# A change to a kernel

A Trainium2 kernel in Tile. Each change is traced through the code before it is run; then its result is given, and at the end why.

## The inputs

The reference program's inputs, by name, type and shape:

~~~text
x: float32 [2, 1024, 256]
ctx_1024: float32 [2, 77, 256]
mask_Bx1xS2_if1: int32 [2, 1, 77]
L0_attn_w_attn: float32 [256, 768]
L0_attn_b_attn: float32 [768]
L0_attn_w_proj: float32 [256, 256]
L0_attn_b_proj: float32 [256]
L0_xattn_Wq: float32 [256, 256]
L0_xattn_bq: float32 [256]
L0_xattn_Wk: float32 [256, 256]
L0_xattn_bk: float32 [256]
L0_xattn_Wv: float32 [256, 256]
L0_xattn_bv: float32 [256]
L0_xattn_Wo: float32 [256, 256]
L0_xattn_bo: float32 [256]
L0_ffn_centroids: float32 [8, 256]
L0_ffn_ln_g: float32 [8, 256]
L0_ffn_ln_b: float32 [8, 256]
L0_ffn_w1: float32 [8, 1024, 256]
L0_ffn_b1: float32 [8, 1024]
L0_ffn_w2: float32 [8, 256, 1024]
L0_ffn_b2: float32 [8, 256]
L1_attn_W_qkv: float32 [256, 3072]
L1_attn_b_qkv: float32 [3072]
L1_attn_W_out: float32 [1024, 256]
L1_attn_b_out: float32 [256]
L1_xattn_w_q: float32 [256, 256]
L1_xattn_b_q: float32 [256]
L1_xattn_w_k: float32 [256, 256]
L1_xattn_b_k: float32 [256]
L1_xattn_w_v: float32 [256, 256]
L1_xattn_b_v: float32 [256]
L1_xattn_w_o: float32 [256, 256]
L1_xattn_b_o: float32 [256]
L1_ffn_ln1_w: float32 [256]
L1_ffn_ln2_w: float32 [256]
L1_ffn_wq: float32 [256, 256]
L1_ffn_wk: float32 [256, 256]
L1_ffn_wv: float32 [256, 256]
L1_ffn_wo: float32 [256, 256]
L1_ffn_gate_w: float32 [8, 256]
L1_ffn_w1: float32 [8, 512, 256]
L1_ffn_w2: float32 [8, 256, 512]
L1_ffn_w3: float32 [8, 512, 256]
~~~

## The kernel

This version passes the check below. Parts that the changes do not touch are left out, as marked.

~~~python
from contextlib import ExitStack
import numpy as np
import concourse.bass as bass
import concourse.tile as tile
from concourse import mybir
from concourse.masks import make_identity
F32 = mybir.dt.float32
BF = mybir.dt.bfloat16
HP = mybir.dt.float16
I32 = mybir.dt.int32
I16 = mybir.dt.int16
U32 = mybir.dt.uint32
# ... lines 13 to 17 left out
B, T, C, S2 = 2, 1024, 256, 77
N = B * T
NT = N // 128
EPS = 1e-5
PAUSE = 4000
PUT = (0.05, 0.15)
ARENA = 131072
class Kern:
    def __init__(self, tc, ctx, d):
        self.tc, self.nc, self.d = tc, tc.nc, d
        nc = self.nc
# ... lines 29 to 35 stand in the diff
        self.ident = self.ctile([128, 128], F32, "ident")
        make_identity(nc, self.ident)
        self.ident_bf = self.ctile([128, 128], BF, "ident_bf")
        nc.vector.tensor_copy(self.ident_bf, self.ident)
        self.arena = self.ctile([128, ARENA // 4], F32, "arena")
        self.zero8, self.one8 = d["c_zero"], d["c_one"]
        self.lg = [self.ctile([128, NT, 8], F32, f"lg{i}") for i in range(2)]
        self.top, self.oh = self.ctile([128, 2, NT], F32, "top"), self.ctile([128, 2 * NT, 8], BF, "oh")
        self.first = self.ctile([128, NT, 1], F32, "first")
        self.rev = iota_f(self, self.const, "rev", [128, 1, 8], [[0, 1], [-1, 8]], base=8)
        self.ltri, self.ones = self.ctile([128, 128], BF, "ltri"), self.ctile([128, 128], BF, "ones")
        nc.gpsimd.memset(self.ones, 1.0)
        nc.gpsimd.memset(self.ltri, 1.0)
        nc.gpsimd.affine_select(
            self.ltri, self.ltri, pattern=[[1, 128]], compare_op=ALU.is_ge, fill=0.0, base=-1, channel_multiplier=-1
        )
        self.ce = [self.ctile([128, 16], F32, f"ce{i}") for i in range(2)]
        for c in self.ce:
            nc.gpsimd.memset(c[:, 0:8], 0.0)
        self.cnt = self.ctile([128, 8], I32, "cnt")
        self.posf = self.ctile([128, 2 * NT, 1], F32, "posf")
        self.gate = [self.ctile([128, 2, 8], F32, f"gate{i}") for i in range(2)]
        self.ln2 = self.ctile([128, 2], F32, "ln2")
        self.bo1 = self.ctile([128, C], F32, "bo1")
        park = lambda shape, name: self.dram.tile(shape, HP, tag=name, name=name, bufs=1)
        self.pk_m0, self.pk_m1 = park([8, 128, 8192], "pk_m0"), park([8, 128, 6144], "pk_m1")
        self.pk_qk, self.pk_v = park([128, 8, 2, 2, 256], "pk_qk"), park([128, 2, 2, 1024], "pk_v")
        self.pk_out = park([128, 2, 2048], "pk_out")
        self.pk_x, self.pk_fa = park([128, 3072], "pk_x"), park([128, 2, 2560], "pk_fa")
        self.pk_b12 = park([16, 1280], "pk_b12")
        self.pk_kx = park([128, B * 16 * S2], "pk_kx")
        self.pk_vx = self.dram.tile([S2, B * 512], F32, tag="pk_vx", name="pk_vx", bufs=1)
        self.xd = [self.dram.tile([N, C], F32, tag=f"xd{i}", name=f"xd{i}", bufs=1) for i in range(2)]
    def view(self, at, shape, dt):
# ... lines 70 to 73 left out
        if len(shape) > 2:
            names = "abcde"[: len(shape) - 1]
            v = v.rearrange(f"p ({' '.join(names)}) -> p {' '.join(names)}", **dict(zip(names[1:], shape[2:])))
# ... lines 77 to 91 left out
        return self.const.tile(shape, dt, tag=name, name=name)
    def psum(self, ctx, name, **bufs):
        self.ps = ctx.enter_context(self.tc.tile_pool(name=name, bufs=1, space=PSUM, reuse_waits="tile"))
        self.bufs = bufs
    def pst(self, tag):
        if tag == "misc":
            self.turn += 1
            tag = ("se", "sm")[self.turn % 2] if self.solo else "sm"
        return self.ps.tile([128, 512], F32, tag=tag, name=tag, bufs=self.bufs[tag])
# ... lines 101 to 117 left out
        shape = list(dst[0].shape)
# ... lines 119 to 125 left out
        nc, shape = self.nc, list(src.shape)
# ... lines 127 to 160 left out
    def rsqrt(self, out, v, n):
        nc, sm = self.nc, self.small
        i1 = sm.tile([128, 16], I32, tag="rs_i", name="rs_i")[:, :n]
        t = sm.tile([128, 16], F32, tag="rs_t", name="rs_t")[:, :n]
# ... lines 165 to 170 left out
    def stats(self, src, n):
        nc, sm = self.nc, self.small
        st = sm.tile([128, 8, 6], F32, tag="bn_st", name="bn_st")
        mv = sm.tile([128, 8, 2], F32, tag="bn_mv", name="bn_mv")[:, :n]
# ... lines 175 to 178 left out
    def layernorm(self, src, out):
        nc, sm, n = self.nc, self.small, src.shape[1]
        mv = self.stats(src, n)
        v = sm.tile([128, 8], F32, tag="ln_v", name="ln_v")[:, :n]
        rs = sm.tile([128, 8], F32, tag="ln_rs", name="ln_rs")[:, :n]
# ... lines 184 to 188 left out
    def rmsnorm(self, src, out):
        nc, sm, n = self.nc, self.small, src.shape[1]
        mv = self.stats(src, n)
        v = sm.tile([128, 8], F32, tag="ln_v", name="ln_v")[:, :n]
        rs = sm.tile([128, 8], F32, tag="ln_rs", name="ln_rs")[:, :n]
# ... lines 194 to 198 left out
    def transpose_split(self, xn, hi, lo):
        nc = self.nc
        for kc in range(2):
            ps = self.pst("misc")
            for t in range(4):
                nc.tensor.transpose(ps[:, bass.ts(t, 128)], xn[:, t, bass.ts(kc, 128)], self.ident)
# ... lines 205 to 236 left out
    def put_m(self, m, qst, hp0, nhp, nq=8):
        nc, sm = self.nc, self.small
        w = 2 * nhp * nq
        st = {}
        def tr():
            st["ps"] = self.pst("misc")
            nc.tensor.transpose(st["ps"][:w, 0:128], m()[:, :w], self.ident)
        def put():
            mt = sm.tile([128, 128], HP, tag="mt", name="mt")
# ... lines 246 to 254 left out
    def max_items(self, qst, kst, hp0, qb, causal):
        nc = self.nc
        st = {}
        def piece(hp2, qt, segs, n, slot):
            def f():
# ... lines 260 to 263 left out
                ps = self.pst("sm").rearrange("p (a k) -> p a k", a=len(segs))
# ... lines 265 to 276 left out
        def last():
# ... lines 278 to 289 left out
        return items, [(1, last)] + self.put_m(lambda: st["m1"], qst[:, :, bass.ts(qb, 512)], hp0, 2, 4)
    def exp_items(self, qst, kst, vst, hp0, g, qb, causal, yt, pp, np_):
# ... lines 292 to 294 left out
        def score(j, q0, n, heads):
            def f():
                ps = self.pst("se").rearrange("p (a k) -> p a k", a=len(heads))
# ... lines 298 to 305 left out
                pt = pp.tile([128, 512], F32, tag="p", name="p").rearrange("p (a k) -> p a k", a=len(heads))
# ... lines 307 to 310 left out
        def pv(j, q0, n, nj):
            def f():
                if j == 0:
                    st["o"] = self.pst("acc")
# ... lines 315 to 320 left out
                if j == nj - 1:
                    st["n"] = self.normalise(st["o"], yt[:, g, bass.ts(qb, 512)], np_)
            return (4 * n / 2.4 + 3, f)
        late = []
        nj = 4 * qb + 4 if causal else 8
        for j in range(nj):
            q0 = max(j * 128, qb * 512) if causal else qb * 512
            n = (qb + 1) * 512 - q0
            per = 2 if n <= 256 else 1
            items += [score(j, q0, n, list(range(h, h + per))) for h in range(0, 4, per)]
# ... lines 331 to 337 stand in the diff
        def score(h4):
            def f():
                ps = self.pst("se")[:S2]
                hp, two = 2 * g + h4 // 2, h4 % 2
                nc.tensor.matmul(ps, cx.kx[:, hp, two, b, :], qx[:, hp, :], start=True, stop=True)
                pt = pp.tile([128, 512], F32, tag="p", name="p")[:S2]
                nc.scalar.activation(pt, ps, AF.Exp, **kw)
# ... lines 345 to 351 stand in the diff
                    start=True, stop=True, tile_position=(0, 32 * h4), skip_group_check=True,
                )
            st["n"] = self.normalise(o, yt[:, g, :], np_)
        return [score(h4) for h4 in range(4)] + [(856, pv)], [(1, lambda: st["n"]())]
    def normalise(self, o, y, np_):
        nc = self.nc
        t = np_.tile([128, 16, 32], F32, tag="nt", name="nt")
        rz = np_.tile([128, 16, 1], F32, tag="nz", name="nz")
        w = np_.tile([128, 16, 16], F32, tag="nw", name="nw")
        h = np_.tile([128, 16, 32], HP, tag="nh", name="nh")
        nc.vector.transpose(t.rearrange("p a b -> p (a b)"), o)
        nc.vector.reciprocal(rz, t[:, :, 16:17])
        self.norm.tensor_tensor(w, t[:, :, 0:16], rz.broadcast_to([128, 16, 16]), ALU.mult)
# ... lines 365 to 367 left out
    def outproj16_items(self, yt, w, dst, t0, q):
        nc = self.nc
        whi, wlo = w
        def piece(t2):
            def f():
                ps = self.pst("misc")
                for u in range(2):
                    k = 0
                    for g in range(4):
                        for a in (whi, wlo):
                            nc.tensor.matmul(
                                ps[:, bass.ts(u, 256)], yt[:, g, bass.ts(2 * t2 + u, 128)], a[:, g, :],
# ... lines 380 to 395 left out
def merge(*streams):
    at = []
    for i, (items, a, z) in enumerate(streams):
        total = sum(c for c, _ in items) or 1
        done = 0
        for k, (c, f) in enumerate(items):
            at.append((a + (z - a) * done / total, i, k, f))
            done += c
    for _, _, _, f in sorted(at, key=lambda x: x[:3]):
        f()
def pause(ns):
    return (ns, lambda: None)
def run_attn(K, prep_b, prep_v, prep_u, mx, ex, fin, extra, lag, also=()):
    K.solo = True
    parts, puts = prep_u(0)
    merge((prep_b(0), 0, 0), (parts[: len(parts) // 2] + puts[:1] + parts[len(parts) // 2 :] + puts[1:], 0, 0.5), (prep_v(0), 0.5, 1), *also)
    K.solo = False
    done, old, put = {}, [], []
    for s in range(16 + lag):
# ... lines 415 to 417 left out
        prev, tail = done.pop(s - lag, ([], []))
# ... lines 419 to 437 left out
        merge(*streams)
        old = tail
        if s == 7 + lag:
            merge((old, 0, 0), (fin(0, 0) + fin(0, 1), 0, 0.5), (prep_v(1), 0.5, 1))
            old = []
        if s == 13 + lag:
            merge((old, 0, 0), (fin(1, 0), 0, 1))
            old = []
    return old + fin(1, 1)
class Carve:
    def __init__(self, K, pool, a, c):
        self.K, self.pool, self.a, self.c, self.left = K, pool, a, c, []
    def tile(self, shape, dt, tag, name):
        if tag == "nz":
            return self.K.small.tile(shape, dt, tag="nz", name=name)
        if tag in ("p", "nt") and not (tag == "p" and self.left):
            src = self.a if tag == "p" else self.c
            self.buf = self.pool.tile([128, 2, T], HP, tag=src, name=src, bufs=3).rearrange("p a t -> p (a t)")
            self.left = [self.buf[:, :1024], self.buf[:, 1024:]] if tag == "p" else []
        if tag == "p":
            return self.left.pop(0).bitcast(F32)
# ... lines 459 to 464 stand in the diff
        kb = 1024
        self.qx = [K.view(a, [128, 8, 512], HP) for a in at["qx"]]
        self.xn = K.view(at["xn"], [128, 4, C], F32)
        self.xh = [K.view(at["xh"] + i * 2 * kb, [128, 2, 512], HP) for i in range(2)]
        self.hl = [[K.view(at["hl"] + (2 * c + i) * kb, [128, 512], HP) for i in range(2)] for c in range(2)]
        self.kx, self.vx = K.view(at["kx"], [128, 8, 2, B, S2], HP), K.view(at["vx"], [S2, B, 16, 32], F32)
        self.wq = K.view(at["wq"], [128, 2, 256], HP), K.view(at["wq"] + kb, [128, 2, 256], BF)
# ... lines 472 to 479 stand in the diff
        half = lambda x, n: x.rearrange("p a b -> p (a b)").bitcast(HP)
        nc.sync.dma_start(half(self.wq[0], 512), w[:, 0:512])
        nc.sync.dma_start(half(self.wq[1], 512), w[:, 512:1024])
        nc.sync.dma_start(self.kx.rearrange("p a b c e -> p (a b c e)"), K.pk_kx)
        nc.sync.dma_start(self.vx.rearrange("p a b c -> p (a b c)"), K.pk_vx)
    def load_wo(self):
        for i, a in enumerate(self.wo):
            src = self.K.pk_x[:, 1024 * (i + 1) : 1024 * (i + 2)]
            self.K.nc.sync.dma_start(a.rearrange("p a b -> p (a b)").bitcast(HP), src)
    def fresh(self, i, clear):
        nc, q = self.K.nc, self.qx[i]
        if clear:
            nc.gpsimd.memset(q.rearrange("p a b -> p (a b)").bitcast(F32), 0.0)
        for two in range(2):
            p = 64 * two
            if not clear:
                nc.sync.dma_start(q[p + 32 : p + 33, :, :], self.K.zero8[:, :, :512])
# ... lines 497 to 505 stand in the diff
        def turn():
            K.transpose_split(self.xn, *self.xh)
        def part(c):
            def f():
                hi, lo = self.hl[c]
                ps = K.pst("misc")
                K.proj_fm(ps, self.wq, self.xh, 128 * c, 0)
                nc.scalar.activation(hi, ps, AF.Identity, bias=self.bq[:, c : c + 1])
                nc.vector.scalar_tensor_tensor(lo, ps, self.bq[:, c : c + 1], hi, ALU.add, ALU.subtract)
                K.stack(lambda two: q[:, 4 * c : 4 * c + 4, :], hi, lo, "hhl", "q")
            return (1300, f)
# ... lines 517 to 523 stand in the diff
                if "m" not in st:
                    st["m"] = K.small.tile([128, 2, 8, 4], F32, tag="mxa", name="mxa", bufs=2)
                ps = K.pst("sm")[:, : nh * 2 * S2].rearrange("p (h two k) -> p h two k", two=2, k=S2)
                for hp in range(nh):
                    for two in range(2):
                        nc.tensor.matmul(
                            ps[:, hp, two, :], q[:, h0 + hp, bass.ts(qt, 128)], self.kx[:, h0 + hp, two, b, :],
                            start=True, stop=True,
                        )
                nc.vector.tensor_reduce(
                    st["m"].rearrange("p two h q -> p q h two")[:, qt, h0 : h0 + nh, :], ps, AX.X, ALU.max, negate=True
                )
            return (nh * 2 * 35, f)
        return [piece(qt, h0, nh) for qt in range(4) for h0, nh in ((0, 3), (3, 3), (6, 2))] + K.put_m(
            lambda: st["m"].rearrange("p a b c -> p (a b c)"), q, 0, 8, 4
        )
    def s3(self, hb):
# ... lines 541 to 547 stand in the diff
def context(K, p, kx, vx, at, masked):
    nc, d = K.nc, K.d
    pos, flat = [at], kx.rearrange("p h two b t -> p h two (b t)")
    def tmp(shape, dt):
        v = K.view(pos[0], shape, dt)
        pos[0] += (int(np.prod(shape[1:])) * mybir.dt.size(dt) + 31) // 32 * 32
        return v
    ct, wk, wv = tmp([128, 2, B * S2], F32), tmp([128, 2, 256], F32), tmp([128, 2, 256], F32)
    bk, bv = tmp([128, 2], F32), tmp([S2, 256], F32)
    hl = [[tmp([128, B * S2], HP) for _ in range(2)] for _ in range(2)]
# ... lines 558 to 564 left out
    def load():
        nc.gpsimd.memset(kx.rearrange("p a b c e -> p (a b c e)").bitcast(F32), 0.0)
        for two in range(2):
            nc.gpsimd.memset(flat[64 * two + 32 : 64 * two + 33, :, two, :], 1.0)
        nc.gpsimd.memset(vx[:, :, :, 16:32], 1.0)
# ... lines 570 to 577 left out
    def keys(c):
        def f():
            ps = K.pst("misc")[:, : B * S2]
            for kc in range(2):
                nc.tensor.matmul(ps, wk[:, kc, bass.ts(c, 128)], ct[:, kc, :], start=(kc == 0), stop=(kc == 1))
            hi, lo = hl[c]
# ... lines 584 to 594 left out
    def values(b):
        def f():
            ps = K.pst("misc")[:S2, :256]
            for kc in range(2):
                nc.tensor.matmul(ps, ct[:, kc, b * S2 : (b + 1) * S2], wv[:, kc, :], start=(kc == 0), stop=(kc == 1))
            nc.vector.tensor_tensor(
                vx[:, b, :, 0:16], ps.rearrange("p (h d) -> p h d", d=16), bv.rearrange("p (h d) -> p h d", d=16), ALU.add
# ... lines 602 to 630 left out
def bias_rows(K, stage):
    nc = K.nc
    def part(i):
        def f():
            cols = bass.ts(i, 640)
            bf = stage.tile([128, 1024], F32, tag="raw", name="raw")[:8, :640]
            hl = stage.tile([128, 2048], HP, tag="out", name="out")[:8, :1280]
            bh, bl = hl[:, :640], hl[:, 640:]
# ... lines 639 to 647 left out
        at = 65536 * (1 - i) + 8192 * e + 4096 * q
# ... lines 649 to 653 left out
        at, n = (49152 + 8192 * e, 4096) if i == 0 else (4096 * e, 2048)
# ... lines 655 to 667 left out
def parked_l1(K, stage):
# ... lines 669 to 681 left out
    def fold(i):
        def use(raw):
# ... lines 684 to 686 left out
            ps = K.pst("misc")[:, :C]
# ... lines 688 to 691 left out
    wo = d["L1_attn_W_out"].rearrange("(kc p) f -> p kc f", p=128)
    po = K.pk_out.rearrange("p h (a f) -> p h a f", a=8)
    for i in range(2):
        r = slice(4 * i, 4 * i + 4)
        items.append((1, lambda r=r, i=i: K.park_split(stage, wo[:, r], po[:, 0, r], po[:, 1, r], use=fold(i))))
# ... lines 697 to 704 left out
    for s, nm in enumerate(("wq", "wk", "wv")):
        src = d[p + nm].rearrange("(kc p) f -> p kc f", p=128)
        items.append((1, lambda src=src, s=s: K.park_split(stage, src, f(0, s * 512, 512, 2), f(1, s * 512, 512, 2), ln1)))
    items.append((1, lambda: K.park_split(stage, d[p + "wo"], f(0, 1536, 1024, 4), f(1, 1536, 1024, 4))))
# ... lines 709 to 712 left out
def layer0_attention(K):
    nc, tc, d = K.nc, K.tc, K.d
    kb = 1024
    with ExitStack() as ctx:
        P = lambda name, **kw: ctx.enter_context(tc.tile_pool(name="a0" + name, reuse_waits="tile", **kw))
        K.psum(ctx, "a0ps", se=3, sm=4, acc=1)
        wp, stage = P("w", bufs=1), P("s", bufs=2)
        pp, np_, rp = P("p", bufs=6), P("n", bufs=2), P("r", bufs=2)
        qs, ks = [K.view(a * kb, [128, 4, T], HP) for a in (0, 64)], [K.view(a * kb, [128, 4, 2, T], HP) for a in (8, 72)]
        xn = [K.view((24 + 4 * i) * kb, [128, 4, C], F32) for i in range(2)]
        xhi, xlo = K.view(32 * kb, [128, 2, T], HP), K.view(36 * kb, [128, 2, T], HP)
        vst, yt = K.view(88 * kb, [128, 8, 16, 32], F32), K.view(104 * kb, [128, 4, T], HP)
        cos, sin = K.view(122 * kb, [128, T], F32), K.view(59 * kb, [128, T], F32)
# ... lines 726 to 741 left out
        K.cmask, K.cmask_t = (K.view(63 * kb + 256 * i, [128, 128], BF) for i in range(2))
# ... lines 743 to 746 left out
        wo = K.load_split((K.view(118 * kb, [128, 4, 256], HP), K.view(120 * kb, [128, 4, 256], BF)), stage, d["L0_attn_w_proj"])
        swap = [i ^ 1 for i in range(32)]
        def prep_b(b):
            def ln(hf):
                def f():
                    t0 = b * 8 + 4 * hf
                    K.layernorm(K.xres[:, t0 : t0 + 4, :], xn[hf])
                return (1, f)
            def turn(hf):
                return (860, lambda: K.transpose_split(xn[hf], xhi[:, :, bass.ts(hf, 512)], xlo[:, :, bass.ts(hf, 512)]))
            return [ln(0), pause(PAUSE), turn(0), ln(1), pause(PAUSE), turn(1)]
        def prep_v(b):
            def v(t2):
                def f():
                    ps = K.pst("misc")
# ... lines 762 to 769 left out
        def prep_u(u):
            b, c = divmod(u, 2)
            tmp = {}
            def part(s, h):
                cols = bass.ts(h, 512)
                def f1():
                    if h == 0:
                        tmp["hi"] = rp.tile([128, T], HP, tag="rhi", name="rhi", bufs=2)
                        tmp["lo"] = rp.tile([128, T], HP, tag="rlo", name="rlo", bufs=2)
                    ps = K.pst("misc")
                    K.proj_fm(ps, qkv[s], (xhi, xlo), 128 * c, h)
                    tmp["y"] = rp.tile([128, 512], F32, tag="ry", name="ry", bufs=2)
                    nc.scalar.activation(tmp["y"], ps, AF.Identity, bias=bqk[:, 2 * s + c : 2 * s + c + 1])
                def f2():
                    y = tmp["y"]
                    z = rp.tile([128, 512], F32, tag="rz", name="rz", bufs=2)
# ... lines 786 to 795 left out
            def put(s):
                def f():
                    if s == 0:
                        dst = qs[u % 2]
                        view = lambda two: dst
                        if u >= 2:
                            for two in range(2):
                                nc.sync.dma_start(dst[64 * two + 32 : 64 * two + 33, :, :], K.zero8[:, 0:4, :])
                    else:
                        view = lambda two: ks[u % 2][:, :, two, :]
                    K.stack(view, *tmp[s], "hhl" if s == 0 else "hlh", "qk"[s])
# ... lines 807 to 813 stand in the diff
        def parked():
            nc.sync.dma_start(K.pk_kx, kx1.rearrange("p a b c e -> p (a b c e)"))
            nc.sync.dma_start(K.pk_vx, vx1.rearrange("p a b c -> p (a b c)"))
            nc.gpsimd.memset(K.clear(64 * kb, 24 * kb), 0.0)
            K.ones_row(ks[1], 32)
            K.load_split(x.wq, stage, d[p + "Wq"].rearrange("(kc p) f -> p kc f", p=128))
            K.load_split(x.wo, stage, d[p + "Wo"])
# ... lines 821 to 850 stand in the diff
                        lambda b, q: K.outproj16_items(yt, wo, K.xres, b * 8, q), extra, 2)
# ... lines 852 to 860 stand in the diff
        merge((U(a(12, 2)), 0, 1), (U(a(14, 2)), 0, 1), (choice, 0, 0), (load_m0(K, 1)[:8], 0, 0.05))
        choose(K, 0, 12, 4, 26 * kb)
        rank.count(4)
        rank.place()
        return rank.last
def layer1_attention(K):
    nc, tc, d = K.nc, K.tc, K.d
    kb = 1024
    H, HD = 16, 64
    QB = ((0, 3), (3, 3), (6, 2))
    with ExitStack() as ctx:
        P = lambda name, **kw: ctx.enter_context(tc.tile_pool(name="a1" + name, reuse_waits="tile", **kw))
        K.psum(ctx, "a1ps", se=3, sm=3, acc=2)
        wp, qp, pp = P("w", bufs=1), P("q", bufs=2), P("p", bufs=6)
        wqk, wv2 = K.view(0, [128, 8, 2, 2, 256], HP), K.view(16 * kb, [128, 2, 2, 1024], HP)
        wv = wv2[:, 0], wv2[:, 1].bitcast(BF)
        xhi, xlo = K.view(24 * kb, [128, 2, T], HP), K.view(28 * kb, [128, 2, T], HP)
        hl = [[K.view((32 + 8 * i + 2 * j) * kb, [128, T], HP) for j in range(4)] for i in range(2)]
        wo2 = K.view(48 * kb, [128, 2, 8, 256], HP)
        wo = wo2[:, 0], wo2[:, 1].bitcast(BF)
# ... lines 881 to 886 left out
        x = Cross(K, "L1_xattn_", X1, None, None)
        turn = [0, 0]
        def prep_b(b):
# ... lines 890 to 897 left out
            def v(t, g):
                def f():
                    if (t, g) == (7, 0):
                        nc.gpsimd.memset(vst[:, :, :, 128:129], 1.0)
                    ps = K.pst("misc")
# ... lines 903 to 915 left out
        def prep_p(b, hp, q):
            h = hl[hp % 2]
            def part(s, hf):
                def f():
                    ps = K.pst("misc")
# ... lines 921 to 929 left out
                    q[a] = qp.tile([128, 2, T], HP, tag=a, name=a, bufs=3)
                    q[c] = qp.tile([65, 2, T], HP, tag=c, name=c)
# ... lines 932 to 940 left out
        def mx(q):
            st = {}
            def piece(two, qt, k0):
                def f():
                    if "m" not in st:
                        st["m"] = K.small.tile([128, 2, 8, 2], F32, tag="mb", name="mb")
                    ps = K.pst("sm")
# ... lines 948 to 953 left out
            def tr():
                st["ps"] = K.pst("sm")
# ... lines 956 to 962 left out
        def ex(q, hp):
            st = {}
            def score(two, i, kt):
                q0, nq = QB[i]
                n = nq * 128
                def f():
                    ps = K.pst("se")[:, :n]
                    nc.tensor.matmul(ps, q["ka"][:, two, bass.ts(kt, 128)], q["qa"][:, two, q0 * 128 : q0 * 128 + n], start=True, stop=False)
                    nc.tensor.matmul(ps, q["kb"][:, two, bass.ts(kt, 128)], q["qb"][:, two, q0 * 128 : q0 * 128 + n], start=False, stop=True)
                    pt = pp.tile([128, 384], F32, tag="p", name="p")[:, :n]
                    nc.scalar.activation(pt, ps, AF.Exp, scale=0.125)
                    hi = pt.bitcast(BF).rearrange("p (n two) -> p n two", two=2)[:, :, 1]
                    lo = pp.tile([128, 384], HP, tag="pl", name="pl", bufs=4)[:, :n]
# ... lines 976 to 979 left out
            def pv(two, i, kt):
                q0, nq = QB[i]
                def f():
                    if kt == 0:
                        st["o"] = K.pst("acc")[:, : nq * 129].rearrange("p (a d) -> p a d", d=129)
                    acc = st["o"]
                    hi, lo = st.pop((two, i, kt))
                    v = vst[:, kt, 2 * hp + two, :]
                    for a in range(nq):
                        nc.tensor.matmul(
                            acc[:, a, :], hi[:, bass.ts(a, 128)], v, start=(kt == 0 and a == 0), stop=False, skip_group_check=True
                        )
                        nc.tensor.matmul(
                            acc[:, a, 64:129], lo[:, bass.ts(a, 128)], v[:, 64:129], start=False,
                            stop=(kt == 7 and a == nq - 1), skip_group_check=True,
                        )
                    if kt == 7:
                        rz = K.small.tile([128, 3, 1], F32, tag="rz", name="rz")[:, :nq]
                        turn[1] ^= 1
                        t = K.view((121 + turn[1]) * kb, [128, 3, 64], F32)[:, :nq]
                        nc.vector.reciprocal(rz, acc[:, :, 128:129])
                        nc.scalar.copy(t, acc[:, :, 0:64])
                        nc.vector.tensor_tensor(t, acc[:, :, 64:128], t, ALU.add)
                        h = 2 * hp + two
                        nc.gpsimd.tensor_tensor(o[:, q0 : q0 + nq, h * 64 : h * 64 + 64], t, rz.broadcast_to([128, nq, 64]), ALU.mult)
# ... lines 1005 to 1012 left out
        def fin(b):
            def tr(hf, kc):
                def f():
                    ps = K.pst("misc")
# ... lines 1017 to 1021 left out
            def out(hf, t2):
                def f():
                    ps = K.pst("misc")
                    for u in range(2):
                        k = 0
                        for kc in range(8):
                            for x, a in ((oh, wo[0]), (oh, wo[1]), (ol, wo[0])):
# ... lines 1029 to 1037 left out
        def add_y(hb):
            src = K.yd[hb * 512 : (hb + 1) * 512, :].rearrange("(a p) c -> p a c", p=128)
            return nc.gpsimd.dma_start(K.xres[:, 4 * hb : 4 * hb + 4, :], src, accum_op=ALU.add)
        add_y(0), add_y(1)
        (pb, vb), q = prep_b(0), {}
        K.solo = True
        merge((pb, 0, 0))
        K.behind(nc.sync.dma_start(wv2, K.pk_v))
        merge((prep_p(0, 0, q), 0, 1))
        merge((vb[:4], 0, 1))
# ... lines 1048 to 1050 left out
        for w in range(17):
# ... lines 1052 to 1070 left out
            if w == 15:
                fresh = lambda: [x.load(), x.load_wo()] + [x.fresh(i, True) for i in range(3)]
                streams += [([(1, fresh)] + x.s1(0) + x.s1(1), 0.2, 0.9)]
            if w == 16:
                streams += [(x.s2(0) + x.s2(1), 0, 0.5)]
            merge(*streams)
            if w == 0:
# ... lines 1078 to 1080 left out
                for hb in (2, 3):
                    K.behind(add_y(hb))
            if w < 16:
                prev, q = (q, hp), nq
        K.solo = True
        x.yt, x.pp, x.np_ = K.view(72 * kb, [128, 4, 512], HP), Carve(K, qp, "qa", None), Carve(K, qp, None, "ka")
        merge((fin(1), 0, 1), (x.s3(0) + x.s3(1), 0, 0.9), (x.s1(2), 0.55, 1))
        return x
X1 = {k: v * 1024 for k, v in dict(xn=24, xh=28, hl=32, kx=36, vx=41, wq=45, wo=124).items()}
X1["qx"] = [0, 8192, 16384]
def layer1_ffn_attention(K, x):
    nc, tc, d = K.nc, K.tc, K.d
    kb = 1024
    p = "L1_ffn_"
    with ExitStack() as ctx:
        P = lambda name, **kw: ctx.enter_context(tc.tile_pool(name="fa" + name, reuse_waits="tile", **kw))
        K.psum(ctx, "faps", se=3, sm=4, acc=1)
        wp, stage = P("w", bufs=1), P("s", bufs=2)
        pp, np_ = P("p", bufs=7), P("n", bufs=2)
        K.norm = nc.gpsimd
        x.yt, x.pp, x.np_ = wp.tile([128, 4, 512], HP, tag="xyt", name="xyt"), pp, np_
        qs, ks = [K.view(a * kb, [128, 4, T], HP) for a in (48, 0)], [K.view(a * kb, [128, 4, 2, T], HP) for a in (56, 8)]
        vst, yt = K.view(112 * kb, [128, 8, 16, 32], F32), K.view(32 * kb, [128, 4, T], HP)
        xhi, xlo = K.view(72 * kb, [128, 2, T], HP), K.view(76 * kb, [128, 2, T], HP)
        K.h = [K.view(a * kb, [128, 8, C], F32) for a in (86, 24)]
        x.wo = K.view(94 * kb, [128, 4, 256], HP), K.view(96 * kb, [128, 4, 256], BF)
# ... lines 1107 to 1112 left out
        wo = wo2[0], wo2[1].bitcast(BF)
# ... lines 1114 to 1119 left out
        def prep_b(b):
            st = {}
            def ln(hf):
                def f():
                    t0 = b * 8 + 4 * hf
                    h = K.h[b][:, 4 * hf : 4 * hf + 4, :]
                    xn = stage.tile([128, 1024], F32, tag="raw", name="raw").rearrange("p (t c) -> p t c", t=4)
                    K.layernorm(K.xres[:, t0 : t0 + 4, :], h)
                    K.rmsnorm(h, xn)
                    st[hf] = xn
# ... lines 1130 to 1133 left out
        def prep_v(b):
            def v(t2):
                def f():
                    ps = K.pst("misc")
# ... lines 1138 to 1142 left out
        def prep_u(u):
            b, c = divmod(u, 2)
            def part(s, h):
                cols = bass.ts(h, 512)
                def f():
                    if h == 0:
                        tmp["hi"] = wp.tile([128, T], HP, tag="rhi", name="rhi", bufs=2)
                        tmp["lo"] = wp.tile([128, T], HP, tag="rlo", name="rlo", bufs=2)
                    hi, lo = tmp["hi"][:, cols], tmp["lo"][:, cols]
                    ps = K.pst("misc")
# ... lines 1153 to 1170 left out
        def fin(b, q):
            items = K.outproj16_items(yt, wo, K.h[b], 0, q)
# ... lines 1173 to 1178 left out
        ld, rank = load_m1(K, 0), Rank(K, 1, 44 * kb)
# ... lines 1180 to 1184 left out
        def extra(s):
            e = [(bg[s], 0.2, 1)] if s < 16 else []
            if s == 0:
                e += [(x.s3(2) + x.s3(3), 0, 1)]
# ... lines 1189 to 1194 left out
            if 12 <= s:
                e += [(ld[2 * s - 24 : 2 * s - 22] if s < 17 else ld[10:], 0.3, 1)]
            return e
        also = [(x.s1(3), 0, 0.3), (x.s2(2), 0.2, 0.5), (x.s2(3), 0.5, 1)]
        last = run_attn(K, prep_b, prep_v, prep_u, lambda u, hp0, qb: K.max_items(qs[u % 2], ks[u % 2], hp0, qb, False),
                        lambda u, hp0, qb: K.exp_items(qs[u % 2], ks[u % 2], vst, hp0, 2 * (u % 2) + hp0 // 2, qb, False, yt, pp, np_),
                        fin, extra, 2, also)
        merge((last, 0, 1), (load_m1(K, 1)[:6], 0, 1))
        merge((a(12, 2), 0, 1), (a(14, 2), 0, 1))
# ... lines 1204 to 1206 left out
        return rank.last
def iota_f(K, pool, name, shape, pattern, base=0, chan=0):
    i = pool.tile(shape, I32, tag=name + "i", name=name + "i")
    f = pool.tile(shape, F32, tag=name, name=name)
    K.nc.gpsimd.iota(i, pattern=pattern, base=base, channel_multiplier=chan)
    K.nc.vector.tensor_copy(f, i)
    return f
class Route:
    def __init__(self, K, keep, nk, last):
        self.nk, self.nj, self.last = nk, nk * NT, last
        self.ntl = (nk * N + 8 * 127) // 128
        t = lambda shape, dt, name: keep.tile(shape, dt, tag=name, name=name)
        self.src, self.dst = t([128, self.ntl], I32, "src"), t([128, self.ntl], I32, "dst")
        self.emap, self.emf = t([128, self.ntl], I32, "emap"), t([128, self.ntl], F32, "emf")
        self.gs, self.gl = t([128, self.ntl], F32, "gs"), t([128, self.ntl], F32, "gl")
    def consts(self, K, rp):
        nc = K.nc
        self.io = rp.tile([128, 128, NT], I16, tag="io", name="io")
        nc.gpsimd.iota(self.io, pattern=[[1, 128], [0, NT]], base=0, channel_multiplier=0)
        tok = iota_f(K, rp, "tok", [128, NT], [[128, NT]], base=1, chan=1)
        self.tok = rp.tile([128, NT], HP, tag="tokh", name="tokh")
        nc.vector.tensor_copy(self.tok, tok)
        self.none = iota_f(K, rp, "none", [128, 1], [[1, 1]], base=N + 1, chan=1)
    def run(self, K, rp):
        nc, nk, nj, ntl = K.nc, self.nk, self.nj, self.ntl
        V = nc.vector
        t = lambda shape, dt, name: rp.tile(shape, dt, tag=name, name=name)
# ... lines 1234 to 1242 left out
        pi = K.pst("misc")
# ... lines 1244 to 1259 left out
        V.tensor_tensor(
            em, self.io[:, :ntl, 0:1].broadcast_to([128, ntl, 8]),
            self.last.rearrange("p (o e) -> p o e", o=1).broadcast_to([128, ntl, 8]), ALU.is_ge,
# ... lines 1263 to 1266 left out
    def gates(self, K, rp, gate):
        nc, nk, ntl = K.nc, self.nk, self.ntl
        V = nc.vector
        t = lambda shape, dt, name: rp.tile(shape, dt, tag=name, name=name)
        hl, r = t([128, 2, nk, NT], HP, "ghl"), t([128, nk, NT], F32, "gr")
        nc.gpsimd.tensor_copy(hl[:, 0], gate)
        nc.gpsimd.tensor_tensor(r, gate, hl[:, 0], ALU.subtract)
        nc.gpsimd.tensor_scalar(hl[:, 1], r, LOSCALE, None, ALU.mult)
        pg = K.pst("misc").rearrange("p (a t) -> p a t", a=2)[:, :, :ntl]
        w = t([128, 2, ntl, NT], HP, "gw")
        for k in range(nk):
            oht, ohs = self.hot[k]
            for a in range(2):
                g = hl[:, a, k, :].rearrange("p (o t) -> p o t", o=1).broadcast_to([128, ntl, NT])
# ... lines 1281 to 1300 left out
class Rank:
    def __init__(self, K, i, at):
        self.K, self.nj, self.at, self.done = K, (i + 1) * NT, at, 0
    def count(self, n):
        K, nj = self.K, self.nj
        if self.done == 0:
            self.ps = K.pst("misc")[:, : (nj + 1) * 8].rearrange("p (j e) -> p j e", e=8)
# ... lines 1308 to 1313 left out
    def place(self):
        K, nj, ps = self.K, self.nj, self.ps
# ... lines 1316 to 1324 left out
        self.last = c[:, 8:]
# ... lines 1326 to 1329 left out
def logits(K, xn, i, t0, n, stage, g=None):
    nc = K.nc
    st = {}
    def turn():
        st["x"] = xt = stage.tile([128, 2048], HP, tag="out", name="out").bitcast(F32)[:, : n * 256].rearrange("p (k t) -> p k t", k=2)
        for kc in range(2):
            ps = K.pst("misc")[:, : n * 128]
            for t in range(n):
                nc.tensor.transpose(ps[:, bass.ts(t, 128)], xn()[:, t, bass.ts(kc, 128)], K.ident)
            nc.scalar.activation(xt[:, kc, :], ps, AF.Copy, scale=1.0 if g is None else g[:, kc : kc + 1])
    def product():
        ps = K.pst("misc").rearrange("p (t e) -> p t e", e=8)[:, :n]
# ... lines 1342 to 1349 left out
def m0_input(K, t0, n, xn, stage):
    nc = K.nc
    xr = K.xres[:, t0 : t0 + n, :]
    def norm():
        K.layernorm(xr, xn)
    def again():
        xh = stage.tile([128, 1024], F32, tag="raw", name="raw")[:, : n * C].rearrange("p (t c) -> p t c", t=n)
        K.layernorm(xn, xh)
        nc.sync.dma_start(K.rows(K.xd[0], t0, n), xh)
        for t in range(n):
            nc.gpsimd.tensor_tensor(xr[:, t, :], xr[:, t, :], xn[:, t, :], ALU.add)
    return [(1, norm), pause(PAUSE)] + logits(K, lambda: xn, 0, t0, n, stage) + [(1, again)]
def m1_input(K, t0, n, stage):
    nc = K.nc
    st = {}
    def norm():
# ... lines 1366 to 1369 left out
    return [(1, norm), pause(PAUSE)] + logits(K, lambda: st["x"], 1, t0, n, stage, K.ln2)
LOSCALE = 2048.0
def moe_tiles(K, gp, tp, rt, xd, yd, op, scale, step1, w2, nf, b2=None, more=(), ahead=()):
# ... lines 1373 to 1375 left out
    def gather(i, n=2):
        n = min(n, nt - i)
        xg = gp.tile([128, 2, C], F32, tag="xg", name="xg", bufs=3)
# ... lines 1379 to 1381 left out
    def load(i, xg):
        n = xg.shape[1]
        ps = K.pst("x").rearrange("p (u k t) -> p u k t", u=2, k=2)[:, :n]
# ... lines 1385 to 1387 left out
        xe = gp.tile([128, 2, 2, 128], F32, tag="xe", name="xe", bufs=1)[:, :n]
        hi = gp.tile([128, 2, 2, 128], HP, tag="xh", name="xh")[:, :n]
# ... lines 1390 to 1395 left out
    def turn(i):
# ... lines 1397 to 1399 left out
        for q in range(nf // 4):
            ps = K.pst("sm").rearrange("p (f t) -> p f t", f=4)
# ... lines 1402 to 1407 left out
    def second(i):
        hi, lo = hs.pop(i)
        ps, e = K.pst("y"), es.pop(i)
# ... lines 1411 to 1415 left out
        yl = tp.tile([128, C], F32, tag="yl", name="yl", bufs=1)
# ... lines 1417 to 1439 left out
def wide_product(K, ps, w, e, x, c0, stop=True):
# ... lines 1441 to 1445 left out
def layer0_moe(K, last):
    nc, tc, d = K.nc, K.tc, K.d
    p = "L0_ffn_"
    with ExitStack() as ctx:
        P = lambda name, **kw: ctx.enter_context(tc.tile_pool(name="m0" + name, reuse_waits="tile", **kw))
        K.psum(ctx, "m0ps", se=3, sm=2, x=1, y=2)
        K.solo = True
        keep, stage = P("k", bufs=1), P("s", bufs=2)
        kt = lambda shape, dt, name: keep.tile(shape, dt, tag=name, name=name)
        rt = Route(K, keep, 1, last)
        yd = K.dram.tile([N + 128, C], F32, tag="yd", name="yd", bufs=1)
# ... lines 1457 to 1464 left out
        ld = load_m0(K, 1)
        gb = kt([128, 4, rt.ntl], F32, "gb")
        gp = P("g", bufs=2)
        with ExitStack() as c2:
            rp = c2.enter_context(tc.tile_pool(name="m0r", bufs=1, reuse_waits="tile"))
            r_ = lambda shape, dt, name: rp.tile(shape, dt, tag=name, name=name)
            lngb = r_([8, 4, 128], F32, "lngb")
            nc.sync.dma_start(lngb, d[p + "ln_gb"])
            rt.consts(K, rp)
            part = iota_f(K, rp, "part", [128, 1], [[0, 1]], chan=1)
            part8 = r_([128, 1], F32, "part8")
            nc.vector.tensor_scalar(part8, part, -8.0, None, ALU.add)
            rt.run(K, rp)
            sig = r_([128, 1, NT], F32, "sig")
            nc.scalar.activation(sig, K.top[:, 0:1, :], AF.Sigmoid)
            rt.gates(K, rp, sig)
# ... lines 1481 to 1484 left out
            pg = K.pst("misc")[:, : 4 * rt.ntl].rearrange("p (a t) -> p a t", a=4)
# ... lines 1486 to 1488 left out
        tp = P("t", bufs=2)
# ... lines 1490 to 1499 left out
        def step1(i, e, x):
            h = tp.tile([128, 8, 128], F32, tag="h", name="h")
            for hf in range(2):
                ps = K.pst("se")
# ... lines 1504 to 1507 left out
        moe_tiles(K, gp, tp, rt, K.xd[0], yd, ALU.bypass, scale, step1, w2, 8, lambda ps, i: pick_bias(ps, i, 1024, C, True), spread(parked_l1(K, stage), rt.ntl - 3), ld[8:])
        K.yd = yd
def layer1_moe(K, last):
    nc, tc, d = K.nc, K.tc, K.d
    p = "L1_ffn_"
    with ExitStack() as ctx:
        P = lambda name, **kw: ctx.enter_context(tc.tile_pool(name="m1" + name, reuse_waits="tile", **kw))
        K.psum(ctx, "m1ps", se=3, sm=2, x=1, y=2)
        K.solo = True
        keep = P("k", bufs=1)
        kt = lambda shape, dt, name: keep.tile(shape, dt, tag=name, name=name)
        rt = Route(K, keep, 2, last)
# ... lines 1520 to 1528 left out
        gp = P("g", bufs=2)
        with ExitStack() as c2:
            rp = c2.enter_context(tc.tile_pool(name="m1r", bufs=1, reuse_waits="tile"))
            r_ = lambda shape, dt, name: rp.tile(shape, dt, tag=name, name=name)
            rt.consts(K, rp)
            rt.run(K, rp)
# ... lines 1535 to 1538 left out
            rt.gates(K, rp, df)
        tp = P("t", bufs=2)
# ... lines 1541 to 1543 left out
        def step1(i, e, x):
            h = tp.tile([128, 4, 128], F32, tag="h", name="h")
            hf = h.rearrange("p f t -> p (f t)")
            pa, pc = K.pst("se"), K.pst("se")
# ... lines 1548 to 1562 left out
        K = Kern(tc, ctx, d)
        K.out = out
# ... lines 1565 to 1567 left out
def consts():
    inv = (np.float32(1.0) / np.power(np.float32(10000.0), np.arange(0, 16, 2, dtype=np.float32) / np.float32(16))).astype(np.float32)
    ang = (np.arange(T, dtype=np.float32)[:, None] * inv[None, :]).astype(np.float32)
    p = np.arange(128)
    cos = np.cos(ang)[:, (p % 16) // 2].T.astype(np.float32)
    sin = np.sin(ang)[:, (p % 16) // 2].T.astype(np.float32) * np.where(p % 2 == 0, -1, 1).astype(np.float32)[:, None]
    return {"c_cos": cos, "c_sin": sin, "c_zero": np.zeros((1, 8, T), np.float16), "c_one": np.ones((1, 8, T), np.float16)}
def layout(inp):
    a = {k: np.asarray(v) for k, v in inp.items()}
    o = dict(consts())
    o["x"] = a["x"].reshape(N, C)
    o["L0_attn_w_attn"] = a["L0_attn_w_attn"]
    o["L0_attn_bqk"] = a["L0_attn_b_attn"][:512].reshape(4, 128).T
# ... lines 1581 to 1588 left out
    o["maskT"] = o["mask"].T
    for p, nm in (("L0_xattn_", ("Wq", "bq", "Wk", "bk", "Wv", "bv", "Wo", "bo")), ("L1_xattn_", ("w_q", "b_q", "w_k", "b_k", "w_v", "b_v", "w_o", "b_o"))):
        wq, bq, wk, bk, wv, bv, wo, bo = (a[p + x] for x in nm)
        o[p + "Wq"], o[p + "Wk"], o[p + "Wv"] = wq.T, wk.T, wv.T
        o[p + "bq"], o[p + "bk"] = bq.reshape(2, 128).T, bk.reshape(2, 128).T
        o[p + "bv"], o[p + "bo"] = bv[None, :], bo[None, :]
        o[p + "Wo"] = dup(wo.T)
    o["L1_attn_W_qkv"], o["L1_attn_W_out"] = a["L1_attn_W_qkv"], a["L1_attn_W_out"]
    o["L1_attn_bqk"] = a["L1_attn_b_qkv"][:2048].reshape(16, 128).T
    o["L1_attn_bv"] = a["L1_attn_b_qkv"][2048:].reshape(8, 128).T
    o["L1_attn_b_out"] = a["L1_attn_b_out"][None, :]
    for x in ("wq", "wk", "wv"):
        o["L1_ffn_" + x] = a["L1_ffn_" + x].T
    o["L1_ffn_wo"] = dup(a["L1_ffn_wo"].T)
    for x in ("ln1_w", "ln2_w"):
        o["L1_ffn_" + x] = a["L1_ffn_" + x].reshape(2, 128).T
    p = "L0_ffn_"
    o[p + "ln_gb"] = np.concatenate([a[p + x].reshape(8, 2, 128) for x in ("ln_g", "ln_b")], 1)
    o[p + "centroids"] = a[p + "centroids"].T.reshape(2, 128, 8).transpose(1, 0, 2)
# ... lines 1608 to 1611 left out
    o[p + "gate_w"] = a[p + "gate_w"].T.reshape(2, 128, 8).transpose(1, 0, 2)
# ... lines 1613 to 1615 left out
def kernel(**inputs):
# ... lines 1617 to 1625 left out
    return r.results[0]["out"][:N].reshape(B, T, C)
~~~

## The check

Each version is built for the chip and then run in the instruction-level simulator with its race detector on. The run must end, and the outputs must be finite and agree with the reference within bounds. A version can fail by a data race, a semaphore race, a deadlock, NaN or inf, wrong values, a read of memory that it has not written, or a refusal by the build. The simulator fills memory that was never written with NaN and refuses most reads of bytes that still belong to an earlier tile. Tile gives a tile its slot at its first write; tiles of one tag take their slots in the order in which the code first writes them, while other ready work may be reordered; a deadlock over slots is found when the kernel is built.

## Change 1, to the kernel above

~~~diff
--- before.py
+++ after.py
@@ -29,7 +29,7 @@
         P = lambda name, **kw: ctx.enter_context(tc.tile_pool(name=name, reuse_waits="tile", **kw))
         self.const = P("const", bufs=1)
         self.solo, self.turn, self.count = False, 0, 0
-        self.norm = nc.vector
+        self.norm = nc.gpsimd
         self.small = P("small", bufs=3)
         self.dram = P("scr", bufs=2, space=DRAM)
         self.xres = self.ctile([128, NT, C], F32, "xres")
@@ -331,7 +331,7 @@
             items += late
             late = [pv(j, q0, n, nj)]
         return items + late, [(1, lambda: st["n"]())]
-    def cross_items(self, qx, cx, g, b, yt, pp, np_):
+    def cross_items(self, qx, cx, g, b, yt, pp, np_, acc):
         nc = self.nc
         st = {}
         kw = dict(scale=0.25) if cx.scale is None else dict(scale=cx.scale[:, b : b + 1], bias=cx.bias[:, b : b + 1])
@@ -345,7 +345,7 @@
                 st[h4] = pt
             return (216, f)
         def pv():
-            o = self.pst("acc")
+            o = self.pst(acc)
             for h4 in range(4):
                 nc.tensor.matmul(
                     o[32 * h4 : 32 * h4 + 32, :], cx.vx[:, b, 4 * g + h4, :], st[h4],
@@ -459,6 +459,14 @@
         at, n = {"nt": (0, 1024), "nw": (1024, 512), "nh": (1536, 512)}[tag]
         v = self.buf[:, at : at + n]
         return (v if dt == HP else v.bitcast(F32)).rearrange("p (a b) -> p a b", a=16)
+class Turns:
+    def __init__(self, pool, kinds):
+        self.pool, self.kinds, self.n = pool, kinds, 0
+    def tile(self, shape, dt, tag, name):
+        shape, dt, tag = self.kinds[self.n % len(self.kinds)]
+        self.n += 1
+        t = self.pool.tile(shape, dt, tag=tag, name=tag, bufs=2)
+        return t if dt == F32 else t.bitcast(F32)
 class Cross:
     def __init__(self, K, p, at, pp, np_):
         self.K, self.p, self.pp, self.np_ = K, p, pp, np_
@@ -472,8 +480,11 @@
         self.wo = K.view(at["wo"], [128, 4, 256], HP), K.view(at["wo"] + 2 * kb, [128, 4, 256], BF)
         self.yt = K.view(at["yt"], [128, 4, 512], HP) if "yt" in at else None
         self.scale = self.bias = None
+        self.acc = "acc"
         self.bq, self.bo = K.ctile([128, 2], F32, p + "bq"), K.bcast(K.const, K.d[p + "bo"], 256, p + "bo")
         K.nc.sync.dma_start(self.bq, K.d[p + "bq"])
+    def q(self, hb):
+        return self.qx[hb % len(self.qx)]
     def load(self):
         K, nc = self.K, self.K.nc
         w = K.pk_x
@@ -497,9 +508,9 @@
             nc.sync.dma_start(q[p + 49 : p + 50, :, :], self.K.one8[:, :, :512])
     def s1(self, hb):
         K, nc = self.K, self.K.nc
-        q = self.qx[hb % 3]
+        q = self.q(hb)
         def ln():
-            if hb >= 3:
+            if hb >= len(self.qx):
                 for two in range(2):
                     nc.sync.dma_start(q[64 * two + 32 : 64 * two + 33, :, :], K.zero8[:, :, :512])
             K.layernorm(K.xres[:, 4 * hb : 4 * hb + 4, :], self.xn)
@@ -517,7 +528,7 @@
         return [(1, ln), pause(PAUSE), (860, turn), part(0), part(1)]
     def s2(self, hb):
         K, nc = self.K, self.K.nc
-        q, b = self.qx[hb % 3], hb // 2
+        q, b = self.q(hb), hb // 2
         st = {}
         def piece(qt, h0, nh):
             def f():
@@ -541,7 +552,7 @@
         K = self.K
         items, late = [(1, lambda: K.bias_add(K.xres, self.bo, 4 * hb, 4))], []
         for g in range(4):
-            its, tail = K.cross_items(self.qx[hb % 3], self, g, hb // 2, self.yt, self.pp, self.np_)
+            its, tail = K.cross_items(self.q(hb), self, g, hb // 2, self.yt, self.pp, self.np_, self.acc)
             items += its[:-1] + late
             late = its[-1:] + tail
         return items + late + K.outproj16_items(self.yt, self.wo, K.xres, 4 * hb, 0)
@@ -807,7 +818,8 @@
                 return (1, f)
             return sum([part(s, h) for s in range(2) for h in range(2)], []), [put(0), put(1)]
         p = "L0_xattn_"
-        x = Cross(K, p, dict(qx=[0, 8 * kb, 16 * kb], xn=24 * kb, xh=32 * kb, hl=36 * kb, kx=40 * kb, vx=45 * kb, wq=49 * kb, wo=51 * kb, yt=55 * kb), pp, np_)
+        x = Cross(K, p, dict(qx=[32 * kb, 8 * kb, 16 * kb, 0], xn=24 * kb, xh=59 * kb, hl=122 * kb, kx=40 * kb, vx=45 * kb, wq=49 * kb, wo=51 * kb, yt=55 * kb), None, np_)
+        x.acc, x.pp = "sm", Turns(rp, [([128, 512], F32, "ry"), ([128, 512], F32, "rz"), ([128, T], HP, "rhi"), ([128, T], HP, "rlo")])
         cx, x.scale, x.bias = context(K, p, x.kx, x.vx, 64 * kb, True)
         kx1, vx1 = K.view(82 * kb, [128, 8, 2, B, S2], HP), K.view(78 * kb, [S2, B, 16, 32], F32)
         cx1, _, _ = context(K, "L1_xattn_", kx1, vx1, 104 * kb, False)
@@ -821,30 +833,32 @@
             nc.sync.dma_start(K.gate[0], d["L0_ffn_centroids"])
         bg = [[]] + spread(parked_m0(K, stage) + bias_rows(K, stage), 17)
         def fresh():
-            x.fresh(0, False)
             x.fresh(1, True)
             x.fresh(2, True)
+            x.fresh(3, False)
         def extra(s):
             e = [(bg[s], 0, 1)]
             if s in (5, 12):
                 e += [([(1, lambda: K.bias_add(K.xres, bo, s // 12 * 8, 8))], 0.5, 0.5)]
-            if s == 16:
-                e += [(x.s1(2), 0.2, 1)]
-            if s == 17:
-                e += [(x.s2(2), 0.3, 1)]
             if s == 1:
                 e += [([(1, lambda: load_x(K, 1))], 0.5, 0.5)]
                 e += [(cx[1:] + cx1[1:] + [(1, parked)], 0, 1)]
             if s == 0:
                 e += [(cx[:1] + cx1[:1], 0.4, 0.8)]
+            if s == 10:
+                e += [([(1, lambda: x.fresh(0, True))], 0.5, 0.5)]
+            if s == 11:
+                e += [(x.s1(0), 0, 1)]
+            if s == 13:
+                e += [(x.s2(0), 0, 1)]
             if s == 14:
-                e += [([(1, fresh)] + x.s1(0), 0.2, 1)]
+                e += [([(1, fresh)] + x.s1(1), 0.2, 1)]
             if s == 15:
-                e += [(x.s1(1), 0, 1)]
+                e += [(x.s2(1), 0, 1)]
             if s == 16:
-                e += [(x.s2(0), 0, 1)]
+                e += [(x.s1(2), 0, 0.6), (x.s3(0), 0.27, 1)]
             if s == 17:
-                e += [(x.s2(1), 0, 1)]
+                e += [(x.s2(2), 0, 0.5), (x.s3(1), 0.27, 1)]
             return e
         last = run_attn(K, prep_b, prep_v, prep_u, lambda u, hp0, qb: K.max_items(qs[u % 2], ks[u % 2], hp0, qb, True),
                         lambda u, hp0, qb: K.exp_items(qs[u % 2], ks[u % 2], vst, hp0, 2 * (u % 2) + hp0 // 2, qb, True, yt, pp, np_),
@@ -852,9 +866,8 @@
         a = lambda t0, n=4: m0_input(K, t0, n, xn[1][:, t0 % 4 : t0 % 4 + n, :], stage)
         ld = load_m0(K, 0)
         U = lambda items: K.soon(items, 2000)
-        merge((U(last), 0, 0.3), (x.s3(0), 0, 1))
-        merge((U(x.s1(3)), 0, 0.3), (x.s3(1), 0, 1), (ld[:6], 0, 1))
-        merge((x.s3(2), 0, 1), (U(x.s2(3)), 0, 0.3), (a(0) + a(4), 0, 0.8), (ld[6:12], 0, 1))
+        merge((U(last + x.s1(3)), 0, 0.5), (x.s3(2), 0.1, 1), (a(0), 0.2, 1), (ld[:6], 0.6, 1))
+        merge((U(x.s2(3)), 0, 0.5), (a(4), 0, 1), (ld[6:12], 0, 1))
         merge((U(x.s3(3)), 0, 1), (a(8), 0, 0.8), (ld[12:], 0, 1))
         rank = Rank(K, 0, 24 * kb)
         choice = [(1, lambda: choose(K, 0, 0, 12, 26 * kb)), (1, lambda: rank.count(12))]
~~~

### Trace

1. The hunks, in order.
- `self.norm` goes from `nc.vector` to `nc.gpsimd`.
- `cross_items` gains `acc`, the PSUM tag of its output.
- New `Turns` deals out four tags of pool `rp`, `bufs=2`.
- `Cross` gains `self.acc` and `q(hb)`. The zero-row rewrite now starts at `hb >= len(self.qx)`.
- `s1`, `s2` and `s3` index through `q(hb)`.
- Layer 0 Cross: `qx` at 32, 8, 16, 0 KiB, `xh` at 59, `hl` at 122, `acc="sm"`, `pp=Turns`.
- `fresh` now treats 1, 2 and 3. `x.fresh(0, True)` comes at s = 10, and the cross stages are spread over s = 11 to 17.
- The closing merges lose `s3(0)` and `s3(1)` and are regrouped.

2. Is the new norm engine legal? The printed call is `self.norm.tensor_tensor(w, t[:, :, 0:16], rz.broadcast_to(...), ALU.mult)`. `w`, `t` and `rz` all come from SBUF pools or from `Carve`. The PSUM operand `o` is read only by `nc.vector.transpose`. The Trainium skill's PSUM page bars GpSimd from PSUM, and nothing here takes it there. Layer 1 ffn already sets `K.norm = nc.gpsimd`, so the form builds. Lines 365 to 367 are left out.

3. Do the arguments agree? `cross_items(..., self.np_, self.acc)` matches the new signature. `self.acc = "acc"` is set in `__init__`, so layer 1 keeps tag `acc`, which exists in `a1ps` and `faps`. Layer 0 overrides it with `"sm"`, a key of `se=3, sm=4, acc=1`. The bank total stays 8. `Cross` has a method `q` and no attribute of that name; the inner `q = self.q(hb)` is a local.

4. Do the `Turns` shapes fit? `pt = pp.tile(...)[:S2]` needs [128, 512] F32. Tags `ry` and `rz` give that directly. `rhi` and `rlo` are [128, 1024] HP, or 2048 bytes, and bitcast to [128, 512] F32. All four tags keep the shapes and `bufs=2` used in `prep_u`, so the pool does not grow.

5. Can `Turns` slots deadlock? Group g takes one tile of each of the four tags. `pv(g)` is emitted after the four scores of g+1, so at most two tiles per tag are live. Group 2's first score takes the slots of group 0, and the list is scores 0, scores 1, `pv(0)`, tail, scores 2. So `pv(0)` precedes that write. At group 3 the same holds for group 1. The last `pv(3)` closes inside its own `s3`, and no two `s3` run in one merge: `s3(0)` at 16, `s3(1)` at 17, `s3(2)` and `s3(3)` afterwards. Users from `prep_u(3)` come before unit 3's maxima at s = 12. This closes.

6. Can tag `sm` stall? `o = self.pst("sm")` is written by four matmuls and read by `nc.vector.transpose` in the same function. It covers partitions 0 to 127 in four strips of 32, so the transpose reads written data. Beside the cross work, the longer holder is `put_m`'s `st["ps"]` between `tr` and `put`. Its reader depends on no later `sm` tile, and four slots exist. No cycle is found.

7. Can `np_` (`bufs=2`) stall? The exp tail is held into the next window as `old`, and a cross tail follows its own `pv`. A third `nh` could have to wait for an earlier tail, but that tail only reads its tile and needs nothing from the third. It is ready work, so no cycle.

8. Arena map, in KiB. `qs[0]` 0–8, `ks[0]` 8–24, `xn` 24–32, `xhi`/`xlo` 32–40, cross data 40–59, `sin` 59–63, masks from 63, `cos` 122–126. Each `qx` is 8·512·2 = 8 KiB: 32–40, 8–16, 16–24, 0–8. `xh` is 59–63 and ends where the mask starts. `hl` is four views of 1 KiB, 122–126, inside the 128 KiB arena. All are views of one tile whose accesses Tile orders, so the danger is program order, not a race.

9. Are `qs[0]` and `ks[0]` dead at s = 14? Unit u covers s = 4u to 4u+3, and exp lags by 2. Unit 2 uses buffer 0, with maxima in 8–11 and exp in 10–13. `fresh` comes in window 14, so they are dead. `x.fresh(3, False)` treats 0–8 exactly as `fresh(0, False)` treated the old `qx[0]`. The other two are cleared whole.

10. Are `xhi`, `xlo`, `sin` and `cos` dead? `prep_v(1)` is merged after window 9 (`s == 7 + lag`), before the clear at s = 10, 0.5. `prep_u(3)` reads all four. Its parts belong to windows 8 to 11, but the scheduling lines 419 to 437 are left out. The puts overwrite unit 1's buffer, whose exp ends at s = 9, so parts can precede them in 8 and 9. If parts lay past the middle of 10, the clear would zero their input. The printed lines do not show this, so it remains the open risk.

11. Are cross inputs ready? `s1(0)` at 11 and `s1(1)` at 14 read rows 0–7, which `fin(0,0)+fin(0,1)` completed after window 9, with bias at s = 5. `s1(2)` at 16 reads rows 8–11: `fin(1,0)` follows window 15 and bias is at 12. `s1(3)` stands after `fin(1,1)` in the same list `last + x.s1(3)`. `s2(0)` at 13, `s2(1)` at 15 and `s2(2)` at 17 each follow their `s1`. `s3(0)` follows at 16, `s3(1)` at 17, `s3(2)` in the first closing merge. `kx`, `vx`, `wq` and `wo` stay at 40–55 from s = 0 and 1.

12. Does q keep its zero rows? With four buffers, `s1(3)` has `3 >= 4` false, so no rewrite. `qx[3]` was prepared by `fresh` and holds no earlier cross q. Layer 1 has three, so 3 >= 3 rewrites as before.

13. The closing merges. `a(0)` needs `s3(0)`, `a(4)` needs `s3(1)`, and both are done by window 17. `a(8)` needs `s3(2)`, one merge earlier. `a` uses `xn[1]` 28–32, and `x.xn` is 24–28. `ld[:6]` now shares a merge with `last`. By `at = 65536 * (1 - i) + 8192 * e + 4096 * q`, it lies within 64–128, whatever the order of e. `fin(1,1)` reads `yt` 104–112 and `wo` 118–122, and `hl` at 122–126 belongs to `s1(3)`; `last + x.s1(3)` is traced at 0 to 0.5 and `ld[:6]` at 0.6 to 1, so Tile orders a load that overlaps them behind their accesses. The item order is left out. `s3(3)` reads `qx[3]` at 0–8, the same bytes as before.

14. Weighing. No printed line gives a certain fault. The riskiest new access is the memset of 32–40 KiB at s = 10 over `xhi`/`xlo`. Against `prep_v(1)` it is closed by the merge at `s == 7 + lag`; against `prep_u(3)` it rests on unseen lines, and a miss there would give wrong values. The forecast is a pass.

Verdict before the run: it passes the check (chance of passing: 77 in 100).

### Result

The version passed the check.

## Why change 1 passed

A near version deadlocked:

~~~text
DeadlockException: Deadlock detected!
Tile acc_5137 (needed by I-5138, InstMatmult from kernel.py::350) is waiting for a slot of tag 'acc' (without tag= or offset=, a tile's tag is its name) of pool 'a0ps' (bufs=1); all of that tag's slots are held by acc_5066.
Tile p_5105 (needed by I-5106, InstActivation from kernel.py::307) is waiting for a slot of tag 'p' (without tag= or offset=, a tile's tag is its name) of pool 'a0p' (bufs=6); all of that tag's slots are held by p_5077, p_5081, p_5085, p_5089, p_5093, p_5101.
[cut]
~~~

From that version to this one (the hunks that bear on the fault; one other is left out):

~~~diff
--- before.py
+++ after.py
@@ -332,5 +332,5 @@
             late = [pv(j, q0, n, nj)]
         return items + late, [(1, lambda: st["n"]())]
-    def cross_items(self, qx, cx, g, b, yt, pp, np_):
+    def cross_items(self, qx, cx, g, b, yt, pp, np_, acc):
         nc = self.nc
         st = {}
@@ -346,5 +346,5 @@
             return (216, f)
         def pv():
-            o = self.pst("acc")
+            o = self.pst(acc)
             for h4 in range(4):
                 nc.tensor.matmul(
@@ -460,4 +460,12 @@
         v = self.buf[:, at : at + n]
         return (v if dt == HP else v.bitcast(F32)).rearrange("p (a b) -> p a b", a=16)
+class Turns:
+    def __init__(self, pool, kinds):
+        self.pool, self.kinds, self.n = pool, kinds, 0
+    def tile(self, shape, dt, tag, name):
+        shape, dt, tag = self.kinds[self.n % len(self.kinds)]
+        self.n += 1
+        t = self.pool.tile(shape, dt, tag=tag, name=tag, bufs=2)
+        return t if dt == F32 else t.bitcast(F32)
 class Cross:
     def __init__(self, K, p, at, pp, np_):
@@ -473,4 +481,5 @@
         self.yt = K.view(at["yt"], [128, 4, 512], HP) if "yt" in at else None
         self.scale = self.bias = None
+        self.acc = "acc"
         self.bq, self.bo = K.ctile([128, 2], F32, p + "bq"), K.bcast(K.const, K.d[p + "bo"], 256, p + "bo")
         K.nc.sync.dma_start(self.bq, K.d[p + "bq"])
@@ -544,5 +553,5 @@
         items, late = [(1, lambda: K.bias_add(K.xres, self.bo, 4 * hb, 4))], []
         for g in range(4):
-            its, tail = K.cross_items(self.q(hb), self, g, hb // 2, self.yt, self.pp, self.np_)
+            its, tail = K.cross_items(self.q(hb), self, g, hb // 2, self.yt, self.pp, self.np_, self.acc)
             items += its[:-1] + late
             late = its[-1:] + tail
@@ -810,5 +819,6 @@
             return sum([part(s, h) for s in range(2) for h in range(2)], []), [put(0), put(1)]
         p = "L0_xattn_"
-        x = Cross(K, p, dict(qx=[32 * kb, 8 * kb, 16 * kb, 0], xn=24 * kb, xh=59 * kb, hl=122 * kb, kx=40 * kb, vx=45 * kb, wq=49 * kb, wo=51 * kb, yt=55 * kb), pp, np_)
+        x = Cross(K, p, dict(qx=[32 * kb, 8 * kb, 16 * kb, 0], xn=24 * kb, xh=59 * kb, hl=122 * kb, kx=40 * kb, vx=45 * kb, wq=49 * kb, wo=51 * kb, yt=55 * kb), None, np_)
+        x.acc, x.pp = "sm", Turns(rp, [([128, 512], F32, "ry"), ([128, 512], F32, "rz"), ([128, T], HP, "rhi"), ([128, T], HP, "rlo")])
         cx, x.scale, x.bias = context(K, p, x.kx, x.vx, 64 * kb, True)
         kx1, vx1 = K.view(82 * kb, [128, 8, 2, B, S2], HP), K.view(78 * kb, [S2, B, 16, 32], F32)
~~~

The easiest place to break was slot sharing once `s3(0)` and `s3(1)` moved into windows 16 and 17, beside causal `exp_items`. An exp block opens its accumulator at `j == 0` and keeps it until `j == nj - 1`, so it needs fresh score tiles while it holds `acc`. A cross group does the reverse: it holds four score tiles until `pv` gets an accumulator.

The near version drew both from tag `p` of `a0p` (bufs=6) and tag `acc` of `a0ps` (bufs=1). Its message shows the two waits. `acc_5137`, for a cross matmul, waits on `acc_5066`. `p_5105`, for the exp activation, finds all six `p` slots held. Likely `acc_5066` is the exp block's and some of the six are cross tiles; the message does not name the owners.

The rule comes from the message: a tile waits while every slot of its tag is held. Here `x.acc, x.pp = "sm", Turns(rp, ...)` gives cross work another PSUM tag and the pool `rp`, so neither edge remains. Inside `s3`, `items += its[:-1] + late` puts `pv(0)` before the scores of group 2, so two slots per `Turns` tag suffice. Before the change, layer 0 ran its `s3` only after `run_attn`, with no exp block open. Whether one of the two separations alone would do is not run.

On a chip. No chip run of this version is shown, and a pass in the simulator leaves that open.

The trace in hindsight. Steps 5 and 6 decide it: two live tiles per `Turns` tag, and an `sm` accumulator written and read by the transpose within one `pv`. Neither says what the new tags avoid, the shared `acc` and `p` of an open exp block, and step 14 ranks the memset as the riskiest access instead.

Step 13 is false in "`a(8)` needs `s3(2)`, one merge earlier": `s3(2)` is in the first closing merge and `a(8)` in the third, two later. The order still holds.

Step 10 rests on left-out scheduling lines; the pass settles for this build that the clear spoils no needed `xhi`/`xlo` data. Step 7's claim that the tail needs nothing more rests on left-out lines; the pass showed no fault there.

To carry over. When work that holds score tiles until it gets an accumulator is moved beside work that holds an accumulator while it needs score tiles, check every pool tag the two share for a cycle, and count live tiles per tag of any replacement pool.
